# A change to a kernel

A Trainium2 kernel in raw Bass. Each change is traced through the code before it is run; then its result is given, and at the end why.

## The inputs

The reference program's inputs, by name, type and shape:

~~~text
x: float32 [6250, 256]
src: int32 [106250]
dst: int32 [106250]
edge_attr_128: float32 [106250, 128]
edge_weight1: float32 [106250, 1]
node_vec1: float32 [6250, 1]
node_vec1_n2: float32 [6250, 1]
L0_gnn_W1: float32 [256, 512]
L0_gnn_b1: float32 [512]
L0_gnn_g1: float32 [512]
L0_gnn_bt1: float32 [512]
L0_gnn_W2: float32 [512, 256]
L0_gnn_b2: float32 [256]
L0_gnn_g2: float32 [256]
L0_gnn_bt2: float32 [256]
L0_gnn_eps_gin: float32 []
L1_gnn_Wq: float32 [256, 256]
L1_gnn_bq: float32 [256]
L1_gnn_Wk: float32 [256, 256]
L1_gnn_bk: float32 [256]
L1_gnn_Wv: float32 [256, 256]
L1_gnn_bv: float32 [256]
L1_gnn_Wo: float32 [256, 256]
L1_gnn_bo: float32 [256]
L2_gnn_z_in: float32 [512, 256]
L2_gnn_z_out: float32 [512, 256]
L2_gnn_W_cent: float32 [1, 256]
L2_gnn_b_cent: float32 [256]
L2_gnn_W_vor: float32 [1, 256]
L2_gnn_b_vor: float32 [256]
L2_gnn_W_sum: float32 [128, 256]
L2_gnn_b_sum: float32 [256]
L3_gnn_W_in: float32 [256, 256]
L3_gnn_b_in: float32 [256]
L3_gnn_W_out: float32 [256, 256]
L3_gnn_b_out: float32 [256]
L3_gnn_W_ih: float32 [768, 512]
L3_gnn_b_ih: float32 [768]
L3_gnn_W_hh: float32 [768, 256]
L3_gnn_b_hh: float32 [768]
~~~

## The kernel

This version passes the check below. Parts that the changes do not touch are left out, as marked.

~~~python
import numpy as np
import concourse.bass as bass
from concourse import mybir
from contextlib import ExitStack
F32 = mybir.dt.float32
BF16 = mybir.dt.bfloat16
I32 = mybir.dt.int32
ALU = mybir.AluOpType
ACT = mybir.ActivationFunctionType
AX = mybir.AxisListType
P = 128
N, D, E, EA = 6250, 256, 106250, 128
HID = 2 * D
HEADS, HD = 8, 32
SCALE = 1.0 / float(np.sqrt(HD))
EPS = 1e-5
NW = -(-N // P)
NPAD = NW * P
TAIL = N - (NW - 1) * P
NC = -(-E // P) + 1
U = 16
IT = -(-(NC - 1 + NW - 1) // U)
STEPS = IT * U
ROWS = -(-STEPS // P) * P
RT = ROWS // P
HALF = U // 2
# ... lines 27 to 29 left out
GROUPS = P // HEADS
# ... lines 31 to 36 left out
BANKS = 4
BANK = 512
# ... lines 39 to 42 left out
OCT = 8
# ... lines 44 to 64 left out
        self.region, self.at = region, 0
    def take(self, shape, dt=F32):
        words = int(np.prod(shape[1:])) * (2 if dt == BF16 else 4)
        words = -(-words // 4)
        part = self.region[0:shape[0], self.at:self.at + words]
        self.at += words
        assert self.at <= self.region.shape[1], (self.at, self.region.shape)
        if dt != F32:
            part = part.bitcast(dt)
        if len(shape) == 3:
            part = part.rearrange("p (a b) -> p a b", a=shape[1])
        if len(shape) == 4:
            part = part.rearrange("p (a b c) -> p a b c", a=shape[1], b=shape[2])
        return part
def psum(nc, ctx, name, shape, dt=F32):
    return ctx.enter_context(nc.psum_tensor(name, shape, dt))
def sems(nc, k, *names):
    new = [nc.alloc_semaphore(n) for n in names]
    k.stage_sems += new
    return new
# ... lines 85 to 126 left out
    ones = k.ones.bitcast(BF16)
    pe.matmul(spare, ones[:, 0:1], ones[:, 0:1], start=True, stop=True)
def take_banks(act, k, ends, sums, width, place, s_sum, s_taken, s_free, turn=0):
    for w in range(NW):
        at = (w + 1 + turn) % BANKS * BANK
# ... lines 132 to 141 left out
        room = Arena(k.big[:, :])
# ... lines 143 to 292 left out
    ones = room.take([P, 2], BF16)
# ... lines 294 to 297 left out
    room = k.binning
# ... lines 299 to 315 left out
    work = Kit()
# ... lines 317 to 439 left out
        at = k.place
        part = bin_i
# ... lines 442 to 450 left out
    work.fill, work.filled, work.tensor, work.vector, work.finish = fill_oct, filled, tensor, vector, finish
# ... lines 452 to 455 left out
        room = Arena(k.side)
# ... lines 457 to 466 left out
        work = bin_positions(nc, k, ctx, room)
# ... lines 468 to 524 left out
def node_window(w):
    return bass.ds(w * D, D)
def sum_window(w, width=D):
    return bass.ds(w * AW, width)
# ... lines 529 to 536 left out
    for turn in range(0, (NW - 1 - lead) // PLACES):
        for part in range(PLACES):
# ... lines 539 to 542 left out
def early(w, n):
    return isinstance(w, int) and w < n
# ... lines 545 to 549 left out
def gin_mlp(nc, k, a):
    with ExitStack() as ctx:
# ... lines 552 to 558 left out
        room = Arena(fixed.region[:, fixed.at:])
# ... lines 560 to 563 left out
        stats = room.take([P, 4, NW * 6])
        lines = room.take([P, 4, D])
        nodes_in = room.take([P, 2, NW])
        gates = room.take([P, 4, D])
        both = room.take([P, 2, D])
        zps = [psum(nc, ctx, f"gin_z{i}", [P, 512]) for i in range(2)]
        tps = [psum(nc, ctx, f"gin_t{i}", [P, 512]) for i in range(2)]
# ... lines 571 to 575 left out
        s_w, s_eps, s_z, s_zps, s_zt, s_t, s_stat, s_kept, s_norm1, s_root = sems(
# ... lines 577 to 579 left out
        s_line, s_gate, s_both, s_lines, s_cols = sems(nc, k, *(f"ng_{n}" for n in ("line", "gate", "both", "lines", "cols")))
        s_sent = sems(nc, k, "ng_sent0", "ng_sent1")
        with nc.Block() as block:
            @block.sync
            def _(sp):
# ... lines 585 to 594 left out
                def send(w, slot, nodes):
# ... lines 596 to 604 left out
            def _(pool):
                def add_gates(w, slot, nodes):
                    pool.wait_ge(s_gate, w + 1)
                    if not early(w, 2):
                        pool.wait_ge(s_sent[slot], (w - slot) * 8)
                    pool.tensor_tensor(both[:, slot, :], gates[:, slot * 2, :], gates[:, slot * 2 + 1, :],
                                       ALU.add).then_inc(s_both, 1)
# ... lines 612 to 616 left out
            def _(dve):
# ... lines 618 to 626 left out
                def measure(w, slot, nodes):
                    dve.wait_ge(s_kept, 2 * w + 2)
                    for m in range(4):
                        here = halves(w)[m // 2][:, m % 2 * P:m % 2 * P + nodes]
                        ins = dve.bn_stats(stats[:, m, bass.ds(w * 6, 6)], here)
# ... lines 632 to 658 left out
            def _(pe):
                def turn(w, slot, nodes):
# ... lines 661 to 663 left out
                    for c in range(2):
                        ins = pe.transpose(zps[slot][:, c * P:(c + 1) * P], z[:, slot, c * P:(c + 1) * P], k.ident[:, :])
                    ins.then_inc(s_zps, 1)
                def hidden(w, slot, nodes):
# ... lines 668 to 670 left out
                    for m in range(4):
                        for c in range(2):
                            ins = pe.matmul(tps[slot][:, m * P:(m + 1) * P], w1[:, c, m * P:(m + 1) * P],
# ... lines 674 to 695 left out
        room = Arena(fixed.region[:, fixed.at:])
# ... lines 697 to 701 left out
        part = room.take([P, 2, D])
# ... lines 703 to 705 left out
        with nc.Block() as block:
# ... lines 707 to 765 left out
            def _(act):
                def activate(w, slot, nodes):
                    if not early(w, 2):
                        act.wait_ge(s_x, w - 1)
                    for m in range(4):
                        here = halves(w)[m // 2][:, m % 2 * P:(m % 2 + 1) * P]
                        ins = act.activation(act1[:, slot, m * P:(m + 1) * P], here, ACT.Relu, bias=shift1[:, m:m + 1],
# ... lines 773 to 778 left out
            def _(pe):
                pe.wait_ge(s_w2, 16 * 4)
                def product(w, slot, nodes):
# ... lines 782 to 784 left out
                    for m in range(4):
                        ins = pe.matmul(ups[slot][:, 0:D], act1[:, slot, m * P:(m + 1) * P], w2[:, m, :],
# ... lines 787 to 794 left out
def gin_close_and_project(nc, k, a):
    with ExitStack() as ctx:
        room = Arena(k.sims[:, 2 * D:])
# ... lines 798 to 801 left out
        turned = room.take([P, 2, D])
        kv = room.take([P, 2, 2 * D])
        part = room.take([P, 2, D])
        stats = room.take([P, 2 * 9])
# ... lines 806 to 809 left out
        s_w, s_part, s_res, s_mom, s_root, s_inv, s_new, s_kept, s_zps, s_zt, s_qkv, s_kv, s_tick = sems(
            nc, k, *(f"qkv_{n}" for n in ("w", "part", "res", "mom", "root", "inv", "new", "kept", "zps", "zt", "qkv",
                                          "kv", "tick")))
        s_out = sems(nc, k, "qkv_out0", "qkv_out1")
        block = ctx.enter_context(nc.Block())
        @block.sync
        def _(sp):
# ... lines 817 to 821 left out
            def send(w, slot, nodes):
# ... lines 823 to 831 left out
        def _(dve):
            dve.sem_inc(s_new, 2)
            dve.wait_ge(s_w, 16 * 6)
            def residual(w, slot, nodes):
                here = part[:, slot, :]
# ... lines 837 to 860 left out
        def _(pool):
            def norm(w, slot, nodes):
                here = part[:, slot, :]
# ... lines 864 to 873 left out
        def _(pe):
# ... lines 875 to 877 left out
            def turn(w, slot, nodes):
                pe.wait_ge(s_new, w + 3)
                pe.wait_ge(s_zt, w + 1)
                for c in range(2):
                    ins = pe.transpose(zps[slot][:, c * P:(c + 1) * P], new[:, slot, c * P:(c + 1) * P], k.ident[:, :])
                ins.then_inc(s_zps, 1)
            def project(w, slot, nodes):
# ... lines 885 to 892 left out
                for c in range(2):
                    ins = pe.matmul(kps[slot][:, :], turned[:, slot, c * P:(c + 1) * P], wkv[:, c, :], start=(c == 0),
# ... lines 895 to 912 left out
def edge_scores(nc, k):
    with ExitStack() as ctx:
        room = Arena(k.acc)
# ... lines 916 to 962 left out
        def _(pe):
            def widen(q):
                it, part = q // (U // QUAD), q % (U // QUAD)
# ... lines 966 to 974 left out
            for it in range(0, IT):
                block_at = load_steps(nc, pe, k.win, it)
# ... lines 977 to 986 left out
        def _(dve):
            def hot(q):
# ... lines 989 to 991 left out
                at = q * QUAD % HALF
# ... lines 993 to 999 left out
            def heads(it, u):
                dve.wait_ge(s_prod, it * U + (U + u + 1))
                at = (it * U + u) * HEADS
# ... lines 1003 to 1023 left out
def spread_part(pool, k, g, first, count):
    if first == 0:
        pool.wait_ge(k.s_staged[g % 2], 16 * (g // 2 + 1))
    for j in range(first, first + count):
        c = g * OCT + j
        pool.indirect_dma_start(k.bin_rows, bass.IndirectOffsetOnAxis(ap=k.place[:, c:c + 1], axis=0),
                                k.staging[:, g % 2, j, :], None).then_inc(k.s_spread[g % 2], 16)
def softmax_weights(nc, k):
    T = 5
    STEPS_OF_SCAN = (9, 17)
    with ExitStack() as ctx:
        room = Arena(k.big[:, :])
# ... lines 1036 to 1047 left out
        tps = [psum(nc, ctx, f"sm_t{i}", [P, P]) for i in range(T)]
        rps = psum(nc, ctx, "sm_r", [1, 2, P])
        cps = psum(nc, ctx, "sm_c", [P, 2])
        s_key, s_mask, s_stage, s_turn, s_in, s_c, s_edge, s_row, s_col, s_back, s_bturn, s_out = sems(
            nc, k, *(f"sm_{n}" for n in ("key", "mask", "stage", "turn", "in", "c", "edge", "row", "col", "back",
                                         "bturn", "out")))
        sims = k.sims.rearrange("p (g j h) -> p j g h", g=GROUPS, h=HEADS)
        flat = k.key_row
        def keys(offset, columns):
            run = flat[P + offset:P + offset + GROUPS * SCAN].rearrange("(g o t) -> g o t", g=GROUPS, o=1)[:, :, columns]
            return run.to_broadcast([GROUPS, HEADS, columns.stop - columns.start])
# ... lines 1059 to 1071 left out
        def _(act):
            act.sem_inc(s_stage, T)
            act.wait_ge(s_mask, 4)
            for it in range(0, GS // T):
                for u in range(T):
                    act.wait_ge(s_turn, it * T + (u + 1))
                    act.copy(stage[:, u, :].rearrange("p (g h) -> p g h", g=GROUPS),
                             sims[:, bass.ds(it * T + u, 1), :, :].rearrange("p j g h -> p (j g) h")).then_inc(s_stage, 1)
            act.wait_ge(s_c, STEPS_OF_SCAN[1])
            for it in range(0, GS // T):
                for u in range(T):
                    act.wait_ge(s_turn, it * T + (GS + u + 1))
                    act.copy(stage[:, u, :], three[:, bass.ds(it * T * P + u * P, P)]).then_inc(s_stage, 1)
            act.wait_ge(s_out, GS + T)
            act.activation(k.sims, k.sims, ACT.Exp, scale=SCALE).then_inc(s_back, 1)
        @block.tensor
        def _(pe):
            pe.sem_inc(s_turn, T)
            def turn(base):
                for it in range(0, GS // T):
                    for u in range(T):
                        pe.wait_ge(s_stage, it * T + (base + T + u + 1))
                        pe.wait_ge(s_in if base == 0 else s_out, it * T + (u + 1))
                        pe.transpose(tps[u][:, :], stage[:, u, :], k.ident[:, :]).then_inc(s_turn, 1)
            def edges(n):
# ... lines 1097 to 1100 left out
                pe.matmul(cps[:, n:n + 1], row_in[:, :], k.ones[0:1, 0:1], start=True, stop=True).then_inc(s_row, 1)
            turn(0)
            edges(0)
            edges(1)
            turn(GS)
        @block.vector
        def _(dve):
# ... lines 1108 to 1113 left out
            dve.tensor_scalar(neg[:, :], neg[:, :], -BIG, None, ALU.mult).then_inc(s_mask, 1)
            dve.wait_ge(s_mask, 3)
            by_step = k.sims.rearrange("p (i h) -> p i h", h=HEADS)
            dve.tensor_tensor(by_step, by_step, neg[:, :].unsqueeze(2).to_broadcast([P, STEPS, HEADS]),
                              ALU.add).then_inc(s_mask, 1)
            dve.sem_inc(s_in, T)
            for it in range(0, GS // T):
                for u in range(T):
                    dve.wait_ge(s_turn, it * T + (T + u + 1))
                    dve.tensor_scalar(three[:, bass.ds(it * T * P + u * P, P)], tps[u][:, :], 1.0, None,
                                      ALU.mult).then_inc(s_in, 1)
            done = [0]
            c = lambda: dve.wait_ge(s_c, done[0])
            def next_c(ins):
                ins.then_inc(s_c, 1)
                done[0] += 1
            def scan(n, out, near, data, tail):
# ... lines 1131 to 1134 left out
                by_head = lambda row: row.rearrange("o (h g) -> o h g", h=HEADS)
                by_run = lambda row: row.rearrange("o (g h) -> o h g", h=HEADS)
# ... lines 1137 to 1140 left out
                first = 0 if n == 0 else GROUPS - 1
                next_c(dve.memset(by_head(row_open)[:, :, first:first + 1], LOW))
# ... lines 1143 to 1161 left out
            assert done[0] == STEPS_OF_SCAN[0], done
            scan(1, three, drop[:, 1:SCAN + 1], one, slice(0, 1))
            assert done[0] == STEPS_OF_SCAN[1], done
            dve.sem_inc(s_out, T)
            for it in range(0, GS // T):
                for u in range(T):
                    here = sims[:, bass.ds(it * T + u, 1), :, :].rearrange("p j g h -> p (j g) h")
                    dve.wait_ge(s_turn, it * T + (GS + T + u + 1))
                    dve.tensor_tensor(here, here, tps[u][:, :].rearrange("p (g h) -> p g h", g=GROUPS),
                                      ALU.subtract).then_inc(s_out, 1)
def weighted_sums(nc, k):
    with ExitStack() as ctx:
        room = Arena(k.side)
# ... lines 1175 to 1179 left out
        s_zeros, s_hot, s_weight, s_side, s_sum, s_taken, s_free = sems(
            nc, k, *(f"ws_{n}" for n in ("zeros", "hot", "weight", "side", "sum", "taken", "free")))
        s_v = sems(nc, k, *(f"ws_v{q}" for q in range(U // 2)))
# ... lines 1183 to 1195 left out
        def _(act):
            take_banks(act, k, load_ends(nc, act, k.ends), sums, AW, lambda w: k.acc[:, sum_window(w, AW)],
# ... lines 1198 to 1219 left out
        def _(dve):
            def hot(s):
                if s >= HALF:
                    dve.wait_ge(s_sum, s + QUAD - HALF + 1)
                compare(dve, k, onehot[:, s % HALF:s % HALF + QUAD, :], None, k.dst[:, s:s + QUAD]).then_inc(s_hot, QUAD)
                dve.tensor_scalar(weighted[:, s % HALF:s % HALF + QUAD, D:], k.sims[:, s * HEADS:(s + QUAD) * HEADS].rearrange(
                    "p (s h) -> p s h", h=HEADS), 1.0, None, ALU.mult).then_inc(s_side, QUAD)
            def weigh(s):
                u = s % U
                if s >= HALF:
                    dve.wait_ge(s_sum, s + QUAD - HALF + 1)
                dve.wait_ge(s_v[u // QUAD], 16 * (s // U + 1))
                weight = k.sims[:, s * HEADS:(s + QUAD) * HEADS].rearrange("p (s h) -> p s h", h=HEADS)
                dve.tensor_tensor(weighted[:, s % HALF:s % HALF + QUAD, 0:D].rearrange("p s (h d) -> p s h d", h=HEADS),
                                  ring[:, u:u + QUAD, :].rearrange("p s (h d) -> p s h d", h=HEADS),
                                  weight.unsqueeze(3).to_broadcast([P, QUAD, HEADS, HD]), ALU.mult).then_inc(s_weight, QUAD)
            dve.memset(zeros[:, :], 0.0).then_inc(s_zeros, 1)
            for s in range(0, STEPS, QUAD):
# ... lines 1238 to 1249 stand in the diff
    stats = room.take([P, 2, 6])
# ... lines 1251 to 1288 stand in the diff
                          ALU.max).then_inc(s_share, 1)
        dve.tensor_scalar(k.degrees[:, 0, :], k.count_in[:, :], float(DEGMAX), None, ALU.min).then_inc(s_index, 1)
        dve.wait_ge(s_share, 1)
# ... lines 1292 to 1325 stand in the diff
    LEAD = 2 * QUAD
    with ExitStack() as ctx:
        room = Arena(k.sims)
        ring = room.take([P, RING, OCT * (EW + 2)]).rearrange("p n (r d) -> p n r d", r=OCT)
        onehot = room.take([P, U, P])
        source = room.take([P, 2, OCT])
        zeros = room.take([1, BANK])
        sums = psum(nc, ctx, "as_sums", [P, BANKS * BANK])
        s_zeros, s_one, s_src, s_rel, s_hot, s_sum, s_taken, s_free, s_sources = sems(
            nc, k, *(f"as_{n}" for n in ("zeros", "one", "src", "rel", "hot", "sum", "taken", "free", "sources")))
        s_in = sems(nc, k, *(f"as_in{n}" for n in range(RING)))
        acc = k.attr_acc.rearrange("p w d -> p (w d)")
        first = attend_first(nc, k, a, ctx)
        block = ctx.enter_context(nc.Block())
        @block.sync
        def _(sp):
            first.load(sp)
            for q in range(BIN_OCTS):
                if q >= RING:
                    sp.wait_ge(s_sum, (q - RING + 1) * OCT + 1)
# ... lines 1346 to 1351 stand in the diff
        def _(pool):
            first.pool(pool)
        @block.scalar
        def _(act):
            take_banks(act, k, load_ends(nc, act, k.bin_ends), sums, EW, lambda w: acc[:, w * EW:(w + 1) * EW],
                       s_sum, s_taken, s_free)
        @block.tensor
        def _(pe):
            beside = first.tensor(pe)
            pe.wait_ge(s_zeros, 1)
            clear_banks(pe, k, sums, zeros, s_sum, s_free)
            pe.wait_ge(s_one, 1)
            for s in range(STEPS):
                q, r = s // OCT, s % OCT
# ... lines 1366 to 1376 left out
        def _(dve):
# ... lines 1378 to 1391 left out
            tables(0)
            for s in range(0, LEAD, QUAD):
                hot(s)
            beside = first.vector(dve)
            for s in range(STEPS):
                if s % QUAD == 0 and s + LEAD < STEPS:
                    if (s + LEAD) % OCT == 0:
                        tables((s + LEAD) // OCT)
                    hot(s + LEAD)
                beside(s)
def attend_close(nc, k, a):
    S = 4
    with ExitStack() as ctx:
        room = Arena(k.sims)
# ... lines 1406 to 1412 stand in the diff
        moments2 = room.take([P, S, 2])
        scale2 = room.take([P, S])
        shift2 = room.take([P, S])
        sets = Arena(k.side[:, NW * EW:NW * D - 4 * NW])
        attr = k.attr_acc.rearrange("p w d -> p (w d)")
        z = sets.take([P, S, D])
        b_sum = sets.take([P, D])
        part = sets.take([P, S, D])
        sps = [psum(nc, ctx, f"ac_s{i}", [P, 512]) for i in range(2)]
        pps = [psum(nc, ctx, f"ac_p{i}", [P, 512]) for i in range(2)]
        x = k.X.rearrange("p w d -> p (w d)")
        s_w, s_first, s_root1, s_two, s_stats, s_mom2, s_root2, s_inv2, s_shift2, s_new, s_sent = sems(
            nc, k, *(f"ac_{n}" for n in ("w", "first", "root1", "two", "stats", "mom2", "root2", "inv2", "shift2", "new",
# ... lines 1426 to 1432 stand in the diff
        @block.sync
# ... lines 1434 to 1447 stand in the diff
            def fetch(w, slot, nodes):
                pool.wait_ge(s_index, 1)
                if not early(w, S):
                    pool.wait_ge(s_proj, w - (S - 1))
                pool.indirect_dma_start(z[:, slot, :], None, a["L2_gnn_z_out"], bass.IndirectOffsetOnAxis(
# ... lines 1453 to 1463 stand in the diff
            pe.wait_ge(s_w, 16 * 2)
            def turn_banks(w, slot, nodes):
                if not early(w, 2):
                    pe.wait_ge(s_bturned, w - 1)
# ... lines 1468 to 1474 stand in the diff
                pe.matmul(out, sum_t[:, slot, :], w_sum[:, :], start=True, stop=False)
                pe.matmul(out, k.ident[:, :], z[:, slot, :], start=False, stop=True).then_inc(s_proj, 1)
            over(pe, (turn_banks, 0), (project_sums, 2))
        @block.scalar
        def _(act):
            act.wait_ge(s_first, 1)
            act.activation(scale1[:, :], k.moments1[:, :, 1], ACT.Sqrt, bias=quarter[:, 0:1], scale=0.25).then_inc(s_root1, 1)
            act.wait_ge(s_first, 3)
            def twice(w, slot, nodes):
                if not early(w, S):
                    act.wait_ge(s_new, w - (S - 1))
                act.activation(part[:, slot, :], x[:, node_window(w)], ACT.Identity, bias=shift1[:, w:w + 1],
                               scale=scale1[:, w:w + 1]).then_inc(s_two, 1)
            def copy_turned(w, slot, nodes):
                act.wait_ge(s_bturn, w + 1)
                if not early(w, S):
                    act.wait_ge(s_proj, w - (S - 1))
# ... lines 1492 to 1496 left out
            def close(w, slot, nodes):
                act.wait_ge(s_shift2, w + 1)
                act.activation(x[:, node_window(w)], part[:, slot, :], ACT.Identity, bias=shift2[:, slot:slot + 1],
                               scale=scale2[:, slot:slot + 1]).then_inc(s_new, 1)
            over(act, (close, 4), (copy_turned, 0), (second_root, 3), (twice, 0))
        @block.vector
        def _(dve):
            dve.tensor_scalar(quarter[:, :], k.eps[:, :], 0.25, None, ALU.mult).then_inc(s_first, 1)
            dve.tensor_copy(k.count_out[:, :], k.attr_acc[:, :, EA]).then_inc(s_count, 1)
            dve.wait_ge(s_count, 1)
            dve.tensor_scalar(k.degrees[:, 1, :], k.count_out[:, :], float(DEGMAX), None, ALU.min).then_inc(s_index, 1)
            dve.wait_ge(s_root1, 1)
            dve.reciprocal(scale1[:, :], scale1[:, :]).then_inc(s_first, 1)
            dve.wait_ge(s_first, 2)
            dve.scalar_tensor_tensor(out=shift1[:, :], in0=k.moments1[:, :, 0], scalar=-1.0, in1=scale1[:, :], op0=ALU.mult,
# ... lines 1512 to 1520 stand in the diff
                dve.wait_ge(s_proj, w + 1)
                dve.tensor_tensor(here, here, pps[slot % 2][:, 0:D], ALU.add).then_inc(s_term, 1)
            def measure(w, slot, nodes):
                dve.wait_ge(s_term, w + 1)
                dve.sem_inc(k.s_hold, 1)
                dve.bn_stats(stats[:, slot, :], part[:, slot, :]).then_inc(s_stats, 1)
            def second_moments(w, slot, nodes):
                dve.wait_ge(s_stats, w + 1)
                if not early(w, S):
                    dve.wait_ge(s_new, w - (S - 1))
                dve.sem_inc(k.s_hold, 1)
                dve.bn_aggr(moments2[:, slot, :], stats[:, slot, :]).then_inc(s_mom2, 1)
            def second_inverse(w, slot, nodes):
                dve.wait_ge(s_root2, w + 1)
                dve.reciprocal(scale2[:, slot:slot + 1], scale2[:, slot:slot + 1]).then_inc(s_inv2, 1)
            def second_shift(w, slot, nodes):
                dve.wait_ge(s_inv2, w + 1)
                dve.scalar_tensor_tensor(out=shift2[:, slot:slot + 1], in0=moments2[:, slot, 0:1], scalar=-1.0,
                                         in1=scale2[:, slot:slot + 1], op0=ALU.mult, op1=ALU.mult).then_inc(s_shift2, 1)
            over(dve, (count, 0), (second_inverse, 4), (add_terms, 3), (second_shift, 4), (measure, 3),
# ... lines 1541 to 1543 left out
def gate_weights(k):
    w = Kit()
    room = Arena(k.sims)
# ... lines 1547 to 1549 left out
    w.share = room.take([P, 2, NW])
    w.met = room.take([P, 2, NW])
    return w
def fold_weights(nc, k, a, gps):
    w = k.gate
    room = Arena(k.X.rearrange("p w d -> p (w d)"))
# ... lines 1556 to 1559 left out
    s_w, s_wide, s_mm, s_read, s_share = sems(nc, k, "fw_w", "fw_wide", "fw_mm", "fw_read", "fw_share")
    jobs = [(way, part) for way in range(2) for part in range(3)]
    work = Kit()
    def sync(sp):
        sp.dma_start(w_ih[:, :, :], a["w_ih_t"].rearrange("(c p) m -> p c m", p=P)).then_inc(s_w, 16)
        for n, name in enumerate(("in", "out")):
            sp.dma_start(w_dir[:, 2 * n:2 * n + 2, :],
                         a[f"L3_gnn_W_{name}"].rearrange("(c p) m -> p c m", p=P)).then_inc(s_w, 16)
            sp.dma_start(b_dir[:, 2 * n:2 * n + 2], a[f"L3_gnn_b_{name}"].rearrange("(c p) o -> p (c o)", p=P),
                         allow_slow_non_contiguous=True).then_inc(s_w, 16)
        sp.dma_start(w.hidden[:, :, :], a["w_hh_t"].rearrange("(c p) m -> p c m", p=P)).then_inc(s_w, 16)
    def tensor(pe):
        def step(t):
# ... lines 1573 to 1575 left out
            way, part = jobs[n]
            h, c = part_of // 2, part_of % 2
            lo, hi = ((0, 2 * D), (2 * D, H3))[h]
            if n == 0 and part_of == 0:
                pe.wait_ge(s_w, 16 * 6)
# ... lines 1581 to 1583 left out
            left = b_wide[:, way * 2 + c, :] if part == 2 else w_dir[:, way * 2 + c, part * P:(part + 1) * P]
            ins = pe.matmul(gps[h][:, 0:hi - lo], left, w_ih[:, way * 2 + c, lo:hi], start=(c == 0), stop=(c == 1))
            if c == 1:
                ins.then_inc(s_mm, 1)
        return step
    def vector(dve):
        def step(t):
            n = t - FOLD_AT + 8
            if n == 0:
                dve.wait_ge(s_w, 16 * 6)
            if 0 <= n < 4:
                dve.tensor_scalar(b_wide[:, n, :], k.ones[:, :], b_dir[:, n:n + 1], None, ALU.mult).then_inc(s_wide, 1)
            if n in (4, 5):
                count = (k.count_in, k.count_out)[n - 4]
                dve.tensor_scalar(w.met[:, n - 4, :], count[:, :], 1.0, None, ALU.min)
                dve.tensor_scalar(w.share[:, n - 4, :], count[:, :], 1.0, None, ALU.max).then_inc(s_share, 1)
            if n == 6:
                dve.wait_ge(s_share, 2)
                dve.reciprocal(w.share[:, :, :], w.share[:, :, :]).then_inc(s_share, 1)
            n, part_of = (t - FOLD_AT) // 8, (t - FOLD_AT) % 8
            if 0 <= n < len(jobs) and part_of in (3, 5):
                way, part = jobs[n]
                to = w.ways_bias[:, way, :] if part == 2 else w.ways[:, way * 2 + part, :]
# ... lines 1607 to 1611 left out
    work.sync, work.tensor, work.vector = sync, tensor, vector
    work.s_share = s_share
    return work
def gate_parts(nc, k, ctx, room):
# ... lines 1616 to 1618 left out
    turned = room.take([P, 4 * P])
    gates = room.take([P, 4 * D])
    bias = room.take([P, 4 * D])
    bias_hh = room.take([P, 2 * D])
    tps = psum(nc, ctx, "gp_t", [P, 512])
    gps = [psum(nc, ctx, f"gp_g{i}", [P, 512]) for i in range(2)]
    s_b, s_bias, s_rows, s_turn, s_turned, s_mm, s_gate, s_out = sems(
        nc, k, *(f"gp_{n}" for n in ("b", "bias", "rows", "turn", "turned", "mm", "gate", "out")))
    s_state = sems(nc, k, "gp_state0", "gp_state1")
    work = Kit()
    def load_bias(sp):
        sp.dma_start(bias[:, 0:H3], k.gate_bias[0].to_broadcast([P, H3])).then_inc(s_b, 16)
        sp.dma_start(bias[:, H3:], k.gate_bias[1][:, 2 * D:].to_broadcast([P, D])).then_inc(s_b, 16)
        sp.dma_start(bias_hh[:, :], k.gate_bias[1][:, 0:2 * D].to_broadcast([P, 2 * D])).then_inc(s_b, 16)
    def sync(sp):
        for it in range(NW + 1):
            if it < NW:
                if it >= 2:
                    sp.wait_ge(s_turn, it - 1)
                sp.dma_start(state[:, it % 2, :], k.x3_rows[it * P:(it + 1) * P, :]).then_inc(s_state[it % 2], 16)
            if it:
                sp.wait_ge(s_gate, it * 6)
                sp.dma_start(k.gate_rows[(it - 1) * P:it * P, :], gates).then_inc(s_out, 16)
        sp.wait_ge(s_out, 16 * NW)
    half, last = slice(0, 2 * D), slice(2 * D, H3)
    def vector(dve, s_taken, s_share):
# ... lines 1645 to 1647 left out
        def bias_of(it, way, part, before):
            dve.wait_ge(s_gate, it * 6 + before)
            dve.scalar_tensor_tensor(out=gates[:, part], in0=w.ways_bias[:, way, part],
                                     scalar=w.met[:, way, it:it + 1], in1=gates[:, part], op0=ALU.mult,
                                     op1=ALU.add).then_inc(s_gate, 1)
        def step(it, u):
            if u == 0:
                if it == 0:
                    dve.wait_ge(s_share, 3)
                    dve.wait_ge(s_taken, NW)
                else:
                    dve.wait_ge(s_turn, it)
                dve.tensor_scalar(rows, k.acc[:, sum_window(it)], w.share[:, 0, it:it + 1], None, ALU.mult).then_inc(s_rows, 1)
            if u == 5:
                dve.wait_ge(s_turn, it + 1)
                if it:
                    dve.wait_ge(s_mm, it * 2)
                dve.tensor_copy(turned, tps[:, :]).then_inc(s_turned, 1)
            if u == 10:
                dve.wait_ge(s_mm, it * 2 + 1)
                if it:
                    dve.wait_ge(s_out, it * 16)
                dve.tensor_tensor(gates[:, half], gps[0][:, :], bias[:, half], ALU.add).then_inc(s_gate, 1)
            if u in (11, 12):
                bias_of(it, u - 11, half, u - 10)
            if u == 14:
                dve.wait_ge(s_mm, it * 2 + 2)
                dve.tensor_tensor(gates[:, 2 * D:], gps[1][:, :], bias[:, 2 * D:], ALU.add).then_inc(s_gate, 1)
# ... lines 1676 to 1679 left out
    def tensor(pe):
        def step(it, u):
            if u == 4:
                pe.wait_ge(s_rows, it + 1)
                pe.wait_ge(s_state[it % 2], 16 * (it // 2 + 1))
                if it:
                    pe.wait_ge(s_turned, it)
                for n in range(4):
                    left = rows if n < 2 else state[:, it % 2, :]
                    ins = pe.transpose(tps[:, n * P:(n + 1) * P], left[:, n % 2 * P:(n % 2 + 1) * P], k.ident[:, :])
                ins.then_inc(s_turn, 1)
            if 6 <= u < 14:
                bank, c = (u - 6) // 4, (u - 6) % 4
                left = turned[:, c * P:(c + 1) * P]
                right = w.ways[:, c, :] if c < 2 else w.hidden[:, c - 2, :]
                if c == 0:
                    pe.wait_ge(s_turned, it + 1)
                    if it:
                        pe.wait_ge(s_gate, it * 6 - (5 if bank == 0 else 2))
                if bank == 0:
                    ins = pe.matmul(gps[0][:, :], left, right[:, 0:2 * D], start=(c == 0), stop=(c == 3))
                else:
                    at = 0 if c < 2 else D
                    ins = pe.matmul(gps[1][:, at:at + D], left, right[:, 2 * D:], start=(c % 2 == 0), stop=(c % 2 == 1))
                if c == 3:
                    ins.then_inc(s_mm, 1)
        return step
    work.load_bias, work.sync, work.vector, work.tensor, work.gps = load_bias, sync, vector, tensor, gps
    return work
def last_gathers(nc, k, a):
    with ExitStack() as ctx:
        room = Arena(k.side)
# ... lines 1712 to 1718 left out
        s_zeros, s_hot, s_sum, s_taken, s_free, s_lasts, s_here, s_used = sems(nc, k, *(f"l3_{n}" for n in (
            "zeros", "hot", "sum", "taken", "free", "lasts", "here", "used")))
# ... lines 1721 to 1723 left out
        work = gate_parts(nc, k, ctx, room)
        fold = fold_weights(nc, k, a, work.gps)
# ... lines 1726 to 1728 left out
        def _(pool):
            for n in range(NC + STEPS):
# ... lines 1731 to 1737 left out
                pool.indirect_dma_start(ring[:, u, :], None, k.x3_rows, bass.IndirectOffsetOnAxis(
# ... lines 1739 to 1753 left out
        def _(act):
            take_banks(act, k, load_ends(nc, act, k.ends), sums, D, lambda w: k.acc[:, sum_window(w)],
                       s_sum, s_taken, s_free)
            take_banks(act, k, load_ends(nc, act, k.bin_ends), sums, D, lambda w: outward[:, node_window(w)],
                       s_sum, s_taken, s_free, turn=1)
        @block.tensor
        def _(pe):
# ... lines 1761 to 1764 left out
            for t in range(2 * STEPS):
                u, turn, it = t % U, t // STEPS, (t - STEPS) // U
# ... lines 1767 to 1772 left out
                at = u * D if turn else slot_of(t, node[u], D)
# ... lines 1774 to 1800 left out
def gru_close(nc, k, a):
    w = k.gate
    S = 4
    GROUP = 4
    with ExitStack() as ctx:
        room = Arena(k.side)
# ... lines 1807 to 1809 left out
        gates = room.take([P, S, 4 * D])
        part = room.take([P, S, D])
        stats = room.take([P, S * 6])
# ... lines 1813 to 1815 left out
        tps = [psum(nc, ctx, f"gr_t{i}", [P, 512]) for i in range(2)]
# ... lines 1817 to 1819 left out
        s_mean, s_turn, s_turned, s_mm, s_gate, s_cand, s_tanh, s_new, s_mom, s_kept, s_root, s_inv, s_done, \
            s_out, s_both, s_reset, s_mixed, s_full = sems(nc, k, *(f"gr_{n}" for n in (
# ... lines 1822 to 1825 left out
        over = lambda engine, *stages: over_windows(engine, *stages, slots=S)
        turns = lambda w_, slot: (w_ - slot) * (32 // S)
        @block.sync
        def _(sp):
            def load(w_, slot, nodes):
                if not early(w_, S):
                    sp.wait_ge(s_mom, w_ - (S - 1))
                sp.dma_start(gates[:, slot, :],
                             k.gate_rows[bass.ds(w_ * P, P), :]).then_inc(s_in[slot], 16)
                sp.dma_start(old[:, slot, :], k.x3_rows[bass.ds(w_ * P, P), :]).then_inc(s_in[slot], 16)
# ... lines 1836 to 1844 left out
        def _(pe):
            def turn(w_, slot, nodes):
# ... lines 1847 to 1849 left out
                for c in range(2):
                    ins = pe.transpose(tps[slot % 2][:, c * P:(c + 1) * P], mean[:, slot, c * P:(c + 1) * P], k.ident[:, :])
                ins.then_inc(s_turn, 1)
            def products(w_, slot, nodes):
                pe.wait_ge(s_turned, w_ + 1)
                for lo, hi, used in ((0, 2 * D, s_both), (2 * D, H3, s_cand)):
# ... lines 1856 to 1858 left out
                    for c in range(2):
                        ins = pe.matmul(out, mean_t[:, slot, c * P:(c + 1) * P], w.ways[:, 2 + c, lo:hi], start=(c == 0),
# ... lines 1861 to 1886 left out
        def _(pool):
# ... lines 1888 to 1891 left out
            def mix(w_, slot, nodes):
                here = part[:, slot, :]
# ... lines 1894 to 1936 left out
def build(nc, k, a):
    with ExitStack() as ctx:
# ... lines 1939 to 1945 left out
        k.node_gates = dram("node_gates", [NPAD, D]).ap()
# ... lines 1947 to 1954 left out
        k.acc = k.big[:, 0:NW * AW]
# ... lines 1956 to 1959 left out
        k.count_out = sbuf(nc, ctx, "count_out", [P, NW])
# ... lines 1961 to 1974 left out
        k.moments1 = k.side[:, NW * D - 2 * NW:].rearrange("p (w m) -> p w m", m=2)
        k.degrees = k.side[:, NW * D - 4 * NW:NW * D - 2 * NW].bitcast(I32).rearrange("p (n w) -> p n w", n=2)
        k.ident = sbuf(nc, ctx, "ident", [P, P])
        k.ones = sbuf(nc, ctx, "ones", [P, P])
# ... lines 1979 to 1986 left out
        k.s_hold = nc.alloc_semaphore("s_hold")
        k.s_row = [nc.alloc_semaphore(f"s_row{u}") for u in range(U)]
        k.gate_bias = (a["L3_gnn_b_ih"], a["L3_gnn_b_hh"])
        k.s_z = [nc.alloc_semaphore(f"s_z{i}") for i in range(4)]
# ... lines 1991 to 2057 left out
~~~

## The check

Each version is built for the chip and then run in the instruction-level simulator with its race detector on. The run must end, and the outputs must be finite and agree with the reference within bounds. A version can fail by a data race, a semaphore race, a deadlock, NaN or inf, wrong values, a read of memory that it has not written, or a refusal by the build. The simulator fills memory that was never written with NaN and refuses most reads of bytes that still belong to an earlier tile. The race detector takes semaphore waits and drains, with what follows from them, as order. Queue order serves between TensorE's matmuls and transposes, except in the row-tile case below; on another engine it does not order a compute instruction's write after an earlier compute instruction's read, whatever the distance. It also counts as data races, when nothing orders them, two engines on one PSUM bank and 32-partition quadrant, reads included; two matmuls from different row tiles of one tiling mode into one bank and quadrant; and two Pool instructions in which different Q7 cores both read or both write the same 16 partitions, the cores being counted from each operand's start partition. A wait on an engine's compute instruction covers its earlier compute instructions. Most reads of SBUF or PSUM bytes last written under another tensor's name are refused, padding included.

## Change 1, to the kernel above

~~~diff
--- before.py
+++ after.py
@@ -1238,12 +1238,18 @@
                 hot(s)
                 weigh(s)
 TURN = 17
-DIVIDE_AT, TURN_AT, TURNED_AT, PROJECT_AT, ADD_AT, STATS_AT, MOMENTS_AT = 0, 2, 6, 10, 13, 14, 16
-assert NW * TURN <= STEPS
+DIVIDE_AT, TURN_AT, TURNED_AT, PROJECT_AT, ADD_AT, STATS_AT, MOMENTS_AT = 0, 2, 9, 11, 22, 24, 26
+assert (NW - 1) * TURN + MOMENTS_AT < STEPS
+def block_at(s, at):
+    w = (s - at) // TURN
+    return w if (s - at) % TURN == 0 and 0 <= w < NW else None
 def attend_first(nc, k, a, ctx):
+    SETS = 4
+    AHEAD = 2
     room = Arena(k.side[:, NW * EW:NW * D - 4 * NW])
     wo = room.take([P, 2, D])
-    bo = room.take([1, D])
+    bo = room.take([P, D])
+    gates = room.take([P, SETS, D])
     share = room.take([P, NW, HEADS])
     agg = room.take([P, 2, D])
     agg_t = room.take([P, 2, D])
@@ -1251,38 +1257,61 @@
     tps = [psum(nc, ctx, f"af_t{i}", [P, 512]) for i in range(2)]
     ops = [psum(nc, ctx, f"af_o{i}", [P, 512]) for i in range(2)]
     x = k.X.rearrange("p w d -> p (w d)")
-    s_w, s_share, s_index, s_agg, s_turn, s_turned, s_out, s_part, s_fetched = sems(nc, k, *(
-        f"af_{n}" for n in ("w", "share", "index", "agg", "turn", "turned", "out", "part", "fetched")))
+    s_w, s_bo, s_share, s_index, s_agg, s_turn, s_turned, s_out, s_part, s_biased, s_summed = sems(nc, k, *(
+        f"af_{n}" for n in ("w", "bo", "share", "index", "agg", "turn", "turned", "out", "part", "biased", "summed")))
+    s_gate = sems(nc, k, *(f"af_gate{n}" for n in range(SETS)))
+    s_z = sems(nc, k, *(f"af_z{n}" for n in range(SETS)))
     work = Kit()
     def load(sp):
+        sp.dma_start(bo[:, :], a["L1_gnn_bo"].to_broadcast([P, D])).then_inc(s_bo, 16)
         sp.dma_start(wo[:, :, :], a["wo_t"].rearrange("(c p) m -> p c m", p=P)).then_inc(s_w, 16)
-        sp.dma_start(bo[:, :], a["L1_gnn_bo"]).then_inc(s_w, 16)
+    def load_gates(sp, w):
+        if w >= SETS:
+            sp.wait_ge(s_summed, w - (SETS - 1))
+        sp.dma_start(gates[:, w % SETS, :], k.node_gates[w * P:(w + 1) * P, :]).then_inc(s_gate[w % SETS], 16)
     def pool(pool):
+        def add_bias(w):
+            here = x[:, node_window(w)]
+            pool.tensor_tensor(here, here, bo[:, :], ALU.add).then_inc(s_biased, 1)
+        def add_gates(w):
+            here = k.acc[:, sum_window(w)]
+            pool.wait_ge(s_z[w % SETS], 16 * (w // SETS + 1))
+            pool.wait_ge(s_gate[w % SETS], 16 * (w // SETS + 1))
+            pool.tensor_tensor(here, here, gates[:, w % SETS, :], ALU.add).then_inc(s_summed, 1)
+        pool.wait_ge(s_bo, 16)
+        for w in range(4):
+            add_bias(w)
         pool.wait_ge(s_index, 1)
         for w in range(NW):
+            if w + 4 < NW:
+                add_bias(w + 4)
             pool.wait_ge(s_agg, w + 1)
             pool.indirect_dma_start(k.acc[:, sum_window(w)], None, a["L2_gnn_z_in"], bass.IndirectOffsetOnAxis(
-                ap=k.degrees[:, 0, w:w + 1], axis=0)).then_inc(s_fetched, 16)
-        pool.wait_ge(s_fetched, 16 * NW)
+                ap=k.degrees[:, 0, w:w + 1], axis=0)).then_inc(s_z[w % SETS], 16)
+            if w >= AHEAD:
+                add_gates(w - AHEAD)
+        for w in range(NW - AHEAD, NW):
+            add_gates(w)
     def tensor(pe):
-        pe.wait_ge(s_w, 32)
+        pe.wait_ge(s_w, 16)
         def step(s):
-            w, at = s // TURN, s % TURN
-            if w < NW and at == TURN_AT:
+            w = block_at(s, TURN_AT)
+            if w is not None:
                 pe.wait_ge(s_agg, w + 1)
                 if w >= 2:
                     pe.wait_ge(s_turned, w - 1)
                 for c in range(2):
                     ins = pe.transpose(tps[w % 2][:, c * P:(c + 1) * P], agg[:, w % 2, c * P:(c + 1) * P], k.ident[:, :])
                 ins.then_inc(s_turn, 1)
-            if w < NW and at == PROJECT_AT:
+            w = block_at(s, PROJECT_AT)
+            if w is not None:
                 pe.wait_ge(s_turned, w + 1)
                 if w >= 2:
                     pe.wait_ge(s_part, (w - 2) * 2 + 1)
                 out = ops[w % 2][:, 0:D]
                 for c in range(2):
-                    pe.matmul(out, agg_t[:, w % 2, c * P:(c + 1) * P], wo[:, c, :], start=(c == 0), stop=False)
-                pe.matmul(out, k.ones[0:1, :], bo[:, :], start=False, stop=True).then_inc(s_out, 1)
+                    ins = pe.matmul(out, agg_t[:, w % 2, c * P:(c + 1) * P], wo[:, c, :], start=(c == 0), stop=(c == 1))
+                ins.then_inc(s_out, 1)
         return step
     def vector(dve):
         dve.tensor_scalar(share[:, :, :], k.acc.rearrange("p (w d) -> p w d", d=AW)[:, :, D:], 0.5, None,
@@ -1292,34 +1321,36 @@
         dve.reciprocal(share[:, :, :], share[:, :, :]).then_inc(s_share, 1)
         dve.wait_ge(s_share, 2)
         def step(s):
-            w, at = s // TURN, s % TURN
-            if w >= NW:
-                return
-            slot = w % 2
-            if at == DIVIDE_AT:
-                if w >= 2:
-                    dve.wait_ge(s_turn, w - 1)
-                dve.tensor_tensor(agg[:, slot, :].rearrange("p (h d) -> p h d", h=HEADS),
-                                  k.acc[:, sum_window(w)].rearrange("p (h d) -> p h d", h=HEADS),
-                                  share[:, w, :].unsqueeze(2).to_broadcast([P, HEADS, HD]), ALU.mult).then_inc(s_agg, 1)
-            if at == TURNED_AT:
+            w = block_at(s, MOMENTS_AT)
+            if w is not None:
+                dve.wait_ge(s_part, w * 2 + 2)
+                dve.sem_inc(k.s_hold, 1)
+                dve.bn_aggr(k.moments1[:, w, :], stats[:, w % 2, :])
+            w = block_at(s, STATS_AT)
+            if w is not None:
+                dve.wait_ge(s_part, w * 2 + 1)
+                dve.sem_inc(k.s_hold, 1)
+                dve.bn_stats(stats[:, w % 2, :], x[:, node_window(w)]).then_inc(s_part, 1)
+            w = block_at(s, ADD_AT)
+            if w is not None:
+                dve.wait_ge(s_biased, w + 1)
+                dve.wait_ge(s_out, w + 1)
+                dve.tensor_tensor(x[:, node_window(w)], ops[w % 2][:, 0:D], x[:, node_window(w)], ALU.add).then_inc(s_part, 1)
+            w = block_at(s, TURNED_AT)
+            if w is not None:
                 dve.wait_ge(s_turn, w + 1)
                 if w >= 2:
                     dve.wait_ge(s_out, w - 1)
-                dve.tensor_copy(agg_t[:, slot, :], tps[slot][:, 0:D]).then_inc(s_turned, 1)
-            if at == ADD_AT:
-                dve.wait_ge(s_out, w + 1)
-                dve.tensor_tensor(x[:, node_window(w)], ops[slot][:, 0:D], x[:, node_window(w)], ALU.add).then_inc(s_part, 1)
-            if at == STATS_AT:
-                dve.wait_ge(s_part, w * 2 + 1)
-                dve.sem_inc(k.s_hold, 1)
-                dve.bn_stats(stats[:, slot, :], x[:, node_window(w)]).then_inc(s_part, 1)
-            if at == MOMENTS_AT:
-                dve.wait_ge(s_part, w * 2 + 2)
-                dve.sem_inc(k.s_hold, 1)
-                dve.bn_aggr(k.moments1[:, w, :], stats[:, slot, :])
+                dve.tensor_copy(agg_t[:, w % 2, :], tps[w % 2][:, 0:D]).then_inc(s_turned, 1)
+            w = block_at(s, DIVIDE_AT)
+            if w is not None:
+                if w >= 2:
+                    dve.wait_ge(s_turn, w - 1)
+                dve.tensor_tensor(agg[:, w % 2, :].rearrange("p (h d) -> p h d", h=HEADS),
+                                  k.acc[:, sum_window(w)].rearrange("p (h d) -> p h d", h=HEADS),
+                                  share[:, w, :].unsqueeze(2).to_broadcast([P, HEADS, HD]), ALU.mult).then_inc(s_agg, 1)
         return step
-    work.load, work.pool, work.tensor, work.vector = load, pool, tensor, vector
+    work.load, work.load_gates, work.pool, work.tensor, work.vector = load, load_gates, pool, tensor, vector
     return work
 def attr_sums(nc, k, a):
     RING = 4
@@ -1346,6 +1377,9 @@
                     sp.wait_ge(s_src, 2 * (q - RING + 1))
                 sp.dma_start(ring[:, q % RING, :, 0:ER], k.bin_rows[q * OCT * P:(q + 1) * OCT * P, :].rearrange(
                     "(p r) d -> p r d", p=P)).then_inc(s_in[q % RING], 16)
+                for w in range(NW):
+                    if q == (w + 1) * TURN // OCT:
+                        first.load_gates(sp, w)
             sp.dma_start(k.idx[:, 0:NC], k.src_cols).then_inc(s_sources, 16)
             sp.wait_ge(s_sources, 16)
         @block.gpsimd
@@ -1406,7 +1440,6 @@
         w_sum = room.take([P, D])
         sum_t = room.take([P, S, P])
         stats = room.take([P, S, 6])
-        gates = room.take([P, S, D])
         quarter = room.take([P, 1])
         scale1 = room.take([P, NW])
         shift1 = room.take([P, NW])
@@ -1426,7 +1459,6 @@
                                          "sent")))
         s_count, s_index, s_bturn, s_bturned, s_proj, s_term, s_fetched = sems(
             nc, k, *(f"nt_{n}" for n in ("count", "index", "turn", "turned", "proj", "term", "fetched")))
-        s_gate = sems(nc, k, *(f"nt_gate{i}" for i in range(S)))
         block = ctx.enter_context(nc.Block())
         over = lambda engine, *stages: over_windows(engine, *stages, slots=S)
         turns = lambda w, slot, per: (w - slot) * (16 * per // S)
@@ -1434,14 +1466,10 @@
         def _(sp):
             sp.dma_start(w_sum, a["L2_gnn_W_sum"]).then_inc(s_w, 16)
             sp.dma_start(b_sum, a["L2_gnn_b_sum"].to_broadcast([P, D])).then_inc(s_w, 16)
-            def load(w, slot, nodes):
-                if not early(w, S):
-                    sp.wait_ge(s_proj, w - (S - 1))
-                sp.dma_start(gates[:, slot, :], k.node_gates[bass.ds(w * P, P), :]).then_inc(s_gate[slot], 16)
             def send(w, slot, nodes):
                 sp.wait_ge(s_new, w + 1)
                 sp.dma_start(k.x3_rows[bass.ds(w * P, P), :], x[:, node_window(w)]).then_inc(s_sent, 16)
-            over(sp, (load, 0), (send, 6))
+            over(sp, (send, 6))
             sp.wait_ge(s_sent, 16 * NW)
         @block.gpsimd
         def _(pool):
@@ -1453,11 +1481,9 @@
                     ap=k.degrees[:, 1, w:w + 1], axis=0)).then_inc(k.s_z[slot], 16)
             def add_fetched(w, slot, nodes):
                 here = z[:, slot, :]
+                pool.wait_ge(s_count, w + 2)
                 pool.wait_ge(k.s_z[slot], turns(w, slot, 1) + 16)
                 pool.tensor_tensor(here, here, k.acc[:, sum_window(w)], ALU.add).then_inc(s_fetched, 1)
-                pool.wait_ge(s_count, w + 2)
-                pool.wait_ge(s_fetched, w * 2 + 1)
-                pool.tensor_tensor(here, here, gates[:, slot, :], ALU.add).then_inc(s_fetched, 1)
             over(pool, (fetch, 0), (add_fetched, 1))
         @block.tensor
         def _(pe):
@@ -1468,7 +1494,7 @@
                 pe.transpose(sps[slot % 2][:, 0:P], attr[:, w * EW:w * EW + EA], k.ident[:, :]).then_inc(s_bturn, 1)
             def project_sums(w, slot, nodes):
                 pe.wait_ge(s_bturned, w + 1)
-                pe.wait_ge(s_fetched, w * 2 + 2)
+                pe.wait_ge(s_fetched, w + 1)
                 if not early(w, 2):
                     pe.wait_ge(s_term, w - 1)
                 out = pps[slot % 2][:, 0:D]
@@ -1512,9 +1538,9 @@
                                      op1=ALU.mult).then_inc(s_first, 1)
             dve.wait_ge(s_w, 16 * 2)
             def count(w, slot, nodes):
-                dve.wait_ge(s_gate[slot], turns(w, slot, 1) + 16)
-                dve.scalar_tensor_tensor(out=gates[:, slot, :], in0=b_sum, scalar=k.count_out[:, w:w + 1],
-                                         in1=gates[:, slot, :], op0=ALU.mult, op1=ALU.add).then_inc(s_count, 1)
+                here = k.acc[:, sum_window(w)]
+                dve.scalar_tensor_tensor(out=here, in0=b_sum, scalar=k.count_out[:, w:w + 1], in1=here, op0=ALU.mult,
+                                         op1=ALU.add).then_inc(s_count, 1)
             def add_terms(w, slot, nodes):
                 here = part[:, slot, :]
                 dve.wait_ge(s_two, w + 1)
~~~

### Trace

1. Hunks in order.
- Constants: turned 6→9, project 10→11, add 13→22, stats 14→24, moments 16→26. The assert changes and `block_at` is new.
- `attend_first` space: `bo` grows to `[P, D]` and `gates` `[P, 4, D]` is new, both in `k.side`.
- Semaphores: `s_bo`, `s_biased`, `s_summed`, `s_gate[4]` and `s_z[4]` are new; `s_fetched` goes.
- `load_gates` on SP. Pool gets `add_bias` on `x` and `add_gates` on `k.acc`.
- TensorE loses the bias matmul. The DVE step is reordered, oldest window first.
- `attr_sums`: SP calls `load_gates` at `q == (w + 1) * TURN // OCT`.
- `attend_close`: `gates`, `s_gate` and `load` go. `count` now works on `k.acc`, `add_fetched` is one add, and TensorE waits for `s_fetched` at w+1.

2. Sizes. N=6250 gives NW=49. NC = 831+1 = 832, IT = ceil(879/16) = 55, STEPS = 880. The assert reads 48·17+26 = 842 < 880, so the last moments fall inside the loop. Space grows by 256+1024 words; the passing `attend_close` takes 1024+256+1024 = 2304 words from the same range. The new set is 512+256+1024+392+512+512+12 = 3220 words. EW is defined in left-out lines. With EW a little above EA=128, the range is near 49·126−196 = 5978 words. It fits with thousands to spare, below `k.degrees` and `k.moments1`.

3. Name question: `edge_scores` assigns `block_at = load_steps(...)`. Does that hide the new function? It is local to that engine body, and `attend_first` sees the module's one.

4. Is every gates block loaded? w=0 goes at q=17//8=2, w=1 at 4, w=3 at 8, w=4 at 10, and w=48 at 833//8=104. With BIN_OCTS at 104 (NC/8), the last one would never be issued and Pool would hang. The definition is left out. TensorE, however, runs `for s in range(STEPS)` with `q = s // OCT`, up to 109, and DVE calls `tables((s + LEAD) // OCT)` up to 109. The ring must therefore be filled for 110 octs, and q=104 occurs.

5. Gates slots. `load_gates(4)` waits for `s_summed` ≥ 1, which is add_gates(0). In general w−3 increments mean add_gates(w−4) has finished reading the slot. That add waited for the previous 16 on the same `s_gate`, so two DMAs never share a semaphore in flight. The waited values are 16 for w=0..3, 32 for w=4, and 16·13 for w=48. `s_z[w % 4]`: fetch w is issued in Pool trip w, while add_gates(w−4) with its wait ran in trip w−2. These are also separate.

6. Can SP block the ring and starve the rest? At w=4, q=10, SP needs add_gates(0), in Pool trip 2 after `s_agg` ≥ 3. That is DVE step 34, which needs tables for oct 42//8=5, already loaded. At w=48, q=104, it needs add_gates(44), in trip 46 with `s_agg` ≥ 47. That is DVE step 782, tables oct 98. SP is always about six octs ahead of what it waits on. add_gates(44) also needs gates 44, sent at q=95. No cycle forms.

7. Pool to DVE. ADD(w) waits for `s_biased` ≥ w+1. Windows 0..3 are biased before any wait but `s_bo`, and window w≥4 in trip w−4 before its `s_agg` wait. For w=20 that is trip 16, after add_gates(13), whose gates went at q=29, while ADD(20) is DVE step 362. For w=48 it is trip 44. The order is acyclic, and DVE's read and write of `x` follow Pool's write.

8. TensorE and DVE phases. Window w: transpose at 17w+2, copy at +9, project at +11, add at +22. TensorE at +11 needs DVE's step +9. DVE there has issued one-hots up to about +20, whose 16-slot ring needs sums near +4 to +6, which TensorE passes before +11. DVE at +9 needs TensorE's +2, whose one-hots were made eight or more steps before. Both sides move.

9. Reuse across windows, since add now falls in the next turn. Order for w=0 and 1 on DVE: divide0 0, turned0 9, divide1 17, add0 22, stats0 24, moments0 26, turned1 26, divide2 34, add1 39.
- `agg` slot: divide2 waits for `s_turn` ≥ 1.
- `agg_t` slot: turned2 waits for `s_out` ≥ 1.
- `tps`: transpose2 waits for `s_turned` ≥ 1. `ops`: project2 at 45 waits for `s_part` ≥ 1, add0.
- `s_part` still alternates add and stats (22, 24, 39, 41), so 2w+1 and 2w+2 keep their meaning.

10. `stats[:, w % 2, :]`: bn_stats(2) overwrites what bn_aggr(0) read, and queue order alone would not serve on DVE. bn_stats(2) waits for `s_part` ≥ 5, set by add2, a DVE instruction after bn_aggr(0). Its completion covers the read.

11. `k.acc`: divide w reads it, the fetch DMA waits for `s_agg` ≥ w+1, and the Pool add waits for the full 16 on `s_z`. The share columns start at D, outside the D-wide window. The adds are fp32 SBUF operands from partition 0, so each Q7 core keeps its own 16 partitions. Sixteen new adds or more on Pool touch no PSUM.

12. Does the earlier read of `node_gates` precede its writer? The `ng_` semaphores and `send` are in `gin_mlp`, the stage named before projection and attention. The driver's call order is left out, but the names and data flow put it earlier. The same whole blocks are read as before.

13. Bias arithmetic: before, ops = agg·wo + bo, added to x. Now (x+bo) + agg·wo, with stop on c=1 closing the group. The sum is equal up to rounding. `bo` arrives by broadcast from the `[1, D]` row.

14. `attend_close`. `s_count` is 1 after the copy, and count w makes it w+2; Pool waits for w+2 before reading `k.acc`. DVE's read of `k.acc` follows the block end after Pool's last add. The block exit's drain is not printed, though the last bn_aggr without increment relied on it before. `b_sum` is covered by `s_w` ≥ 32. Each acc window is updated once, so losing the slot wait costs nothing. One increment of `s_fetched` per window matches TensorE's w+1, and z slot reuse still waits for `s_proj`.

15. `over(sp, (send, 6))` has a single late stage. `over_windows` is mostly left out; `send` keeps its offset and its `s_new` wait, so no stray count is visible.

16. Weighing: no printed line yields a fault. The riskiest new access is Pool's in-place gates sum in `k.acc`, closed by the paired `s_z` and `s_gate` waits and, for slot reuse, `sp.wait_ge(s_summed, w - (SETS - 1))`. The remaining doubt is BIN_OCTS and the left-out loop helper. The forecast is a pass.

Verdict before the run: it passes the check (chance of passing: 85 in 100).

### Result

The version passed the check. It also gave the right result on a Trainium2 chip.

## Why change 1 passed

A near version deadlocked:

~~~text
DeadlockException: Deadlock detected!
simulate(): machine quiescent with 10 timeline(s) still parked — deadlock:
  Core 0: PL waits for DVE, DVE waits for SP, SP waits for PL.
  Core 0: PL is stuck at I-91822 (RegisterMove, just before kernel.py:1289): af_agg (Sem142) is 40 and must be >= 41. DVE I-106897 (TensorTensor, kernel.py:1349) would add 1, but comes 5 instructions after I-106889, where DVE is stuck; 8 more instructions would add to it.
[cut]
~~~

From that version to this one:

~~~diff
--- before.py
+++ after.py
@@ -1378,6 +1378,7 @@
                 sp.dma_start(ring[:, q % RING, :, 0:ER], k.bin_rows[q * OCT * P:(q + 1) * OCT * P, :].rearrange(
                     "(p r) d -> p r d", p=P)).then_inc(s_in[q % RING], 16)
-                if q % 2 and q // 2 < NW:
-                    first.load_gates(sp, q // 2)
+                for w in range(NW):
+                    if q == (w + 1) * TURN // OCT:
+                        first.load_gates(sp, w)
             sp.dma_start(k.idx[:, 0:NC], k.src_cols).then_inc(s_sources, 16)
             sp.wait_ge(s_sources, 16)
~~~

The easiest place to break was the cycle SP, Pool, DVE. By the code, `load_gates(w)` waits for w−3 sums. The last of them, add_gates(w−4), runs in Pool trip w−2 after `pool.wait_ge(s_agg, w + 1)`, so it needs divide(w−2), at DVE step 17(w−2). DVE reaches that step only after one-hots 8 steps ahead, whose octs SP loads on the same queue.

The near version sent gates w at q = 2w+1, 16 steps per window against a `TURN` of 17, so its margin shrank. At w=42, q=85, SP has issued octs up to 85 and waits for add_gates(38). Pool's trip 40 wants `s_agg` ≥ 41. DVE step 680 must first run `tables(86)`, likely its parked instruction. The message fits: `af_agg` is 40 and must be ≥ 41, PL waits for DVE, DVE for SP, SP for PL.

`if q == (w + 1) * TURN // OCT:` ties the load to the window pace. Gates 42 go at q = 731//8 = 91, after oct 86. At w=48 it is q=104 against oct 98. The margin no longer shrinks.

The deciding rule is in the code: a wait on SP holds every later DMA on its queue.

The trace in hindsight. Step 6 decided it, following the same three-engine cycle that the near version's message reports. It tested w=4 and w=48 with right numbers: octs 5 and 98, loads at q=10 and q=104.

One statement there is loose: "always about six octs ahead". Its own w=4 gives 10−5 = 5, w=42 gives 91−86 = 5, and w=48 gives 6.

Step 2 is wrong that space grows by 256+1024 words. `take` counts only `shape[1:]`, so `bo` took 256 words as `[1, D]` too, and the growth is the 1024 of `gates`. Its total of 3220 words is right, so the fit stands.

Step 4 inferred the size of BIN_OCTS, which is left out. Steps 12, 14 and 15 leaned on the unprinted stage order, block exit and `over_windows`. The pass settles these for this version: all gates blocks arrive and no race or stuck count appears. The chip result was also right.

To carry over. When a load that waits on a consumer is placed in a queue that also feeds that consumer's predecessors, compare both paces in steps per window at the last windows as well as the first: here 16 against 17 deadlocks only at window 42.
